# List builder of the adjacency: 16-bit copy of the destination list for row gathers, and shorter row and start arithmetic on the Vector engine

A Trainium2 kernel in raw Bass, reviewed for correctness before it was run.

## The reference

~~~python
import numpy as np
import jax
import jax.numpy as jnp
def _softmax(x, axis=-1):
    return jax.nn.softmax(x, axis=axis)
def _gelu(x):
    return jax.nn.gelu(x, approximate=True)
def _silu(x):
    return jax.nn.silu(x)
def _sigmoid(x):
    return jax.nn.sigmoid(x)
def _layernorm(x, axis=-1, eps=1e-05):
    m = jnp.mean(x, axis=axis, keepdims=True)
    v = jnp.var(x, axis=axis, keepdims=True)
    return (x - m) / jnp.sqrt(v + eps)
def _scatter_add(tgt, idx, src, axis=0):
    return tgt.at[idx].add(src)
def _segment_sum(src, seg, n):
    return jax.ops.segment_sum(src, seg, n)
kernel_name = 'mk_gnn_resnorm_d2_gnn_r16_bc76da'
def setup_inputs(seed: int=0):
    np.random.seed(seed)
    _w = jnp.asarray
    def _rec_inputs():
        import jax
        import jax.numpy as jnp
        _gk = jax.random.key(seed)
        x = -0.0003713 + 1 * jax.random.normal(jax.random.fold_in(_gk, 1), (6250, 128), jnp.float32)
        _s = jax.random.randint(jax.random.fold_in(_gk, 2), (100000,), 0, 6250, jnp.int32)
        _d = jax.random.randint(jax.random.fold_in(_gk, 3), (100000,), 0, 6250, jnp.int32)
        _loop = jnp.arange(6250, dtype=jnp.int32)
        src = jnp.concatenate([_s, _d, _loop])
        dst = jnp.concatenate([_d, _s, _loop])
        _o = jnp.argsort(dst, stable=True)
        src = src[_o]
        dst = dst[_o]
        edge_attr_16 = 0.000254156 + 0.999948 * jax.random.normal(jax.random.fold_in(_gk, 11), (206250, 16), jnp.float32)
        edge_attr_16_n2 = 0.000254156 + 0.999948 * jax.random.normal(jax.random.fold_in(_gk, 12), (206250, 16), jnp.float32)
        return (x, src, dst, edge_attr_16, edge_attr_16_n2)
    x, src, dst, edge_attr_16, edge_attr_16_n2 = _rec_inputs()
    def _L0_gnn_setup():
        import jax, jax.numpy as jnp
        import numpy as np
        N_NODES = 6250
        N_EDGES = 100000
        D = 128
        K = 5
        ALPHA = 0.1
        key = jax.random.key(seed)
        k1, k2, k3 = jax.random.split(key, 3)
        x = jax.random.normal(k1, (N_NODES, D), dtype=jnp.float32)
        edge_index = jax.random.randint(k2, (2, N_EDGES), 0, N_NODES, dtype=jnp.int64)
        weight = jax.random.normal(k3, (D, D), dtype=jnp.float32) * (1.0 / np.sqrt(D))
        bias = jnp.zeros((D,), dtype=jnp.float32)
        return {'x': x, 'edge_index': edge_index, 'weight': weight, 'bias': bias}
    _L0_gnn_all = _L0_gnn_setup()
    _L0_gnn_in = {k: v for k, v in _L0_gnn_all.items() if k in ('weight', 'bias')}
    del _L0_gnn_all
    def _L1_gnn_setup():
        import jax, jax.numpy as jnp
        import numpy as np
        N = 3125
        E = 50000
        D_IN = 128
        SH = 16
        EA = 16
        H = 8
        DQ = 64
        DK = 64
        DV = 128
        HID = 64
        def _conv_per_edge(x_src, edge_attr, edge_sh, Wang, Wlin, W1, b1, W2):
            rad = jax.nn.relu(edge_attr @ W1 + b1) @ W2
            g = edge_sh @ Wang.T
            return x_src * g @ Wlin * rad
        key = jax.random.key(seed)
        ks = jax.random.split(key, 20)
        g = lambda k, shape, fan: jax.random.normal(k, shape, jnp.float32) / np.sqrt(fan)
        return {'node_attr': jax.random.normal(ks[0], (N, D_IN), jnp.float32), 'edge_attr': jax.random.normal(ks[1], (E, EA), jnp.float32), 'edge_sh': jax.random.normal(ks[2], (E, SH), jnp.float32), 'Wq': g(ks[3], (D_IN, DQ), D_IN), 'Wang_k': g(ks[4], (D_IN, SH), SH), 'Wlin_k': g(ks[5], (D_IN, DK), D_IN), 'W1k': g(ks[6], (EA, HID), EA), 'b1k': jnp.zeros((HID,), jnp.float32), 'W2k': g(ks[7], (HID, DK), HID), 'Wang_v': g(ks[8], (D_IN, SH), SH), 'Wlin_v': g(ks[9], (D_IN, DV), D_IN), 'W1v': g(ks[10], (EA, HID), EA), 'b1v': jnp.zeros((HID,), jnp.float32), 'W2v': g(ks[11], (HID, DV), HID), 'Wdot': g(ks[12], (DQ // H, DK // H), DQ // H), 'Wout': g(ks[13], (DV, DV), DV), 'edge_index': jax.random.randint(ks[14], (2, E), 0, N, jnp.int64)}
    _L1_gnn_all = _L1_gnn_setup()
    _L1_gnn_in = {k: v for k, v in _L1_gnn_all.items() if k in ('Wq', 'Wang_k', 'Wlin_k', 'W1k', 'b1k', 'W2k', 'Wang_v', 'Wlin_v', 'W1v', 'b1v', 'W2v', 'Wdot', 'Wout')}
    del _L1_gnn_all
    return {'x': x, 'src': src, 'dst': dst, 'edge_attr_16': edge_attr_16, 'edge_attr_16_n2': edge_attr_16_n2, 'L0_gnn_weight': _L0_gnn_in['weight'], 'L0_gnn_bias': _L0_gnn_in['bias'], 'L1_gnn_Wq': _L1_gnn_in['Wq'], 'L1_gnn_Wang_k': _L1_gnn_in['Wang_k'], 'L1_gnn_Wlin_k': _L1_gnn_in['Wlin_k'], 'L1_gnn_W1k': _L1_gnn_in['W1k'], 'L1_gnn_b1k': _L1_gnn_in['b1k'], 'L1_gnn_W2k': _L1_gnn_in['W2k'], 'L1_gnn_Wang_v': _L1_gnn_in['Wang_v'], 'L1_gnn_Wlin_v': _L1_gnn_in['Wlin_v'], 'L1_gnn_W1v': _L1_gnn_in['W1v'], 'L1_gnn_b1v': _L1_gnn_in['b1v'], 'L1_gnn_W2v': _L1_gnn_in['W2v'], 'L1_gnn_Wdot': _L1_gnn_in['Wdot'], 'L1_gnn_Wout': _L1_gnn_in['Wout']}
def reference(x, src, dst, edge_attr_16, edge_attr_16_n2, L0_gnn_weight, L0_gnn_bias, L1_gnn_Wq, L1_gnn_Wang_k, L1_gnn_Wlin_k, L1_gnn_W1k, L1_gnn_b1k, L1_gnn_W2k, L1_gnn_Wang_v, L1_gnn_Wlin_v, L1_gnn_W1v, L1_gnn_b1v, L1_gnn_W2v, L1_gnn_Wdot, L1_gnn_Wout):
    import jax
    import jax.numpy as jnp
    def _L0_gnn_ref(x, edge_index, weight, bias):
        import jax, jax.numpy as jnp
        import numpy as np
        N_NODES = 6250
        N_EDGES = 100000
        D = 128
        K = 5
        ALPHA = 0.1
        N = x.shape[0]
        loops = jnp.tile(jnp.arange(N, dtype=edge_index.dtype)[None, :], (2, 1))
        ei = jnp.concatenate([edge_index, loops], axis=1)
        ew = jnp.ones((ei.shape[1],), dtype=x.dtype)
        row, col = (ei[0], ei[1])
        deg = jax.ops.segment_sum(ew, col, num_segments=N)
        dinv = jnp.where(deg > 0, jax.lax.rsqrt(deg), 0.0).astype(x.dtype)
        w = dinv[row] * ew * dinv[col]
        def spmm(h):
            return jax.ops.segment_sum(h[col] * w[:, None], row, num_segments=N)
        x_out = x * ALPHA
        h = x
        coef = (1.0 - ALPHA) / K
        for _ in range(K):
            h = spmm(h)
            x_out = x_out + coef * h
        return x_out @ weight.T + bias
    def _L1_gnn_ref(node_attr, edge_attr, edge_sh, Wq, Wang_k, Wlin_k, W1k, b1k, W2k, Wang_v, Wlin_v, W1v, b1v, W2v, Wdot, Wout, edge_index):
        import jax, jax.numpy as jnp
        import numpy as np
        N = 3125
        E = 50000
        D_IN = 128
        SH = 16
        EA = 16
        H = 8
        DQ = 64
        DK = 64
        DV = 128
        HID = 64
        def _conv_per_edge(x_src, edge_attr, edge_sh, Wang, Wlin, W1, b1, W2):
            rad = jax.nn.relu(edge_attr @ W1 + b1) @ W2
            g = edge_sh @ Wang.T
            return x_src * g @ Wlin * rad
        src, dst = (edge_index[0], edge_index[1])
        n = node_attr.shape[0]
        e = src.shape[0]
        q = (node_attr @ Wq).reshape(n, H, DQ // H)
        x_src = node_attr[src]
        k = _conv_per_edge(x_src, edge_attr, edge_sh, Wang_k, Wlin_k, W1k, b1k, W2k).reshape(e, H, DK // H)
        v = _conv_per_edge(x_src, edge_attr, edge_sh, Wang_v, Wlin_v, W1v, b1v, W2v).reshape(e, H, DV // H)
        alpha = jnp.einsum('ehq,qk,ehk->eh', q[dst], Wdot, k)
        amax = jax.ops.segment_max(alpha, dst, num_segments=n)
        ealpha = jnp.exp(alpha - amax[dst])
        denom = jax.ops.segment_sum(ealpha, dst, num_segments=n)
        attn = ealpha / denom[dst]
        out = jax.ops.segment_sum(attn[..., None] * v, dst, num_segments=n)
        return out.reshape(n, DV) @ Wout
    edge_index = jnp.stack([src, dst])
    x = _layernorm(x + _L0_gnn_ref(x, edge_index, L0_gnn_weight, L0_gnn_bias), axis=-1)
    x = _layernorm(x + _L1_gnn_ref(x, edge_attr_16, edge_attr_16_n2, L1_gnn_Wq, L1_gnn_Wang_k, L1_gnn_Wlin_k, L1_gnn_W1k, L1_gnn_b1k, L1_gnn_W2k, L1_gnn_Wang_v, L1_gnn_Wlin_v, L1_gnn_W1v, L1_gnn_b1v, L1_gnn_W2v, L1_gnn_Wdot, L1_gnn_Wout, edge_index), axis=-1)
    return x
_drawn_inputs = setup_inputs
def setup_inputs(seed=0):
    import zlib
    import numpy as np
    out = dict(_drawn_inputs(seed))
    spreads = {'L0_gnn_bias': (0.0, 0.1), 'L1_gnn_b1k': (0.0, 0.1), 'L1_gnn_b1v': (0.0, 0.1)}
    factors = {}
    for name, (base, spread) in spreads.items():
        noise = np.random.default_rng([zlib.crc32(name.encode()), seed]).standard_normal(out[name].shape)
        drawn = base * np.exp(spread * noise) if base else spread * noise
        out[name] = jnp.asarray(drawn.astype(out[name].dtype))
    for name, factor in factors.items():
        out[name] = (out[name] * factor).astype(out[name].dtype)
    return out
~~~

## The kernel before

This version passed the check below.

Parts that the change does not touch are left out, as marked.

~~~python
from contextlib import ExitStack
import numpy as np
import concourse.bass as bass
from concourse import mybir
F32 = mybir.dt.float32
BF16 = mybir.dt.bfloat16
F16 = mybir.dt.float16
I32 = mybir.dt.int32
F8 = mybir.dt.float8e4
FR = mybir.dt.float32r
U8 = mybir.dt.uint8
U16 = mybir.dt.uint16
ALU = mybir.AluOpType
ACT = mybir.ActivationFunctionType
AX = mybir.AxisListType
P = 128
D = 128
DQ = 64
H = 8
EA = 16
HID = 64
GT = 4
GE = GT * P
HOPS = 5
ALPHA = 0.1
EPS = 1e-5
BIG = 2.0 ** 100
ROW = D + 2 * H
EXACT = 63
SLOTS = 64
HI = 32
WT = 8
WE = WT * P
PER = 16
MARK = 2.0 ** -11
BIT_16 = 88
BIT_SIXTEENTH = 24
SPAN = 64
EARLY_PAIRS = 2
LOW = 4
# ... lines 41 to 44 left out
def semaphores(nc, ctx):
    held = {}
    def sem(name):
        if name not in held:
            held[name] = ctx.enter_context(nc.semaphore(name))
        return held[name]
    return sem
def clear_spent(eng, spent):
    nums = sorted(spent)
    while nums:
# ... lines 55 to 58 left out
        del nums[0:n]
    spent.clear()
def first(k):
    return isinstance(k, int) and k == 0
# ... lines 63 to 69 left out
def program(nc, a, out):
    N = a["n_nodes"]
    NB = a["x"].shape[0] // P
    NP = NB * P
    TILES = a["src_cols"].shape[1]
    G = TILES // GT
    TRASH = NP * NB
    halves = [(0, NB // 2), (NB // 2, NB)]
    T_bytes = nc.dram_tensor("adjacency_bytes", [NP, P * SPAN], U8, kind="Internal").ap()
    T_full = nc.dram_tensor("adjacency_full", [(TRASH + WE) * P, 1], F32, kind="Internal").ap()
    parts = {kind: nc.dram_tensor(f"parts_{kind}", [2 * EA, G * GE], F32, kind="Internal").ap()
             for kind in ("sh", "ea")}
    x1_table = nc.dram_tensor("x1_table", [NP, D], F32, kind="Internal").ap()
    q_first = nc.dram_tensor("q_first", [G * GE + -(-NP // GE) * GE, DQ], F32, kind="Internal").ap()
    q_table = nc.dram_tensor("q_table", [NP, DQ], F32, kind="Internal").ap()
    by_place = {name: nc.dram_tensor(f"{name}_in_order", [NP], F32, kind="Internal").ap() for name in ("dinv", "q_place")}
    in_order = {name: nc.dram_tensor(f"{name}_in_order", [NP, D], F32, kind="Internal").ap() for name in ("feats",)}
    neg_table = nc.dram_tensor("neg_table", [a["chain_dst"].shape[1] // 2, 2 * P], F32, kind="Internal").ap()
    keep_table = nc.dram_tensor("keep_table", [a["chain_dst"].shape[1] // 2, 2 * P], F32, kind="Internal").ap()
    same_row = nc.dram_tensor("same_row", [1, G * GE], F32, kind="Internal").ap()
    sums_table = nc.dram_tensor("sums_table", [G * GE, ROW], F32, kind="Internal").ap()
    next_table = nc.dram_tensor("next_table", [a["tile_dst"].shape[1], ROW], F32, kind="Internal").ap()
    def as_matrix(t):
        return t[0:NP * NP, :].rearrange("(d s) o -> d (s o)", s=NP)
    def by_block(t):
        return t.rearrange("(b p) d -> p b d", p=P)
    with ExitStack() as whole:
        def keep(name, shape, dt=F32):
            return whole.enter_context(nc.sbuf_tensor(name, shape, dt))
# ... lines 99 to 109 left out
        fpos = keep("fpos", [P, a["tile_dst"].shape[1]])
        crowded = keep("crowded", [P, 1], I32)
        spent = []
        sem = semaphores(nc, whole)
        with ExitStack() as lists:
            def listed(name, shape, dt=F32):
                return lists.enter_context(nc.sbuf_tensor("lists_" + name, shape, dt))
            coarse = listed("coarse", [P, G], I32)
            node = listed("node", [P, NB])
            node_half = listed("node_half", [P, NB])
            row_cells = 2 * -(-NB // 2)
            rows_by = [listed("below_row", [P, row_cells]), listed("row_raw", [P, row_cells]), listed("row", [P, row_cells]),
                       listed("row_i", [P, row_cells], I32)]
            find_crowded(nc, a, crowded, spent, coarse, node, node_half, rows_by, NB, G)
            build_by_lists(nc, sem, a, T_bytes, crowded, 0, same_row, ident, dinv, first_edge, last_edge, has_edges, coarse, node,
                           node_half, rows_by, NB, NP, G)
        build_adjacency(nc, sem, a, T_full, F32, parts, crowded, 1, q_first, same_row, ident, dinv, first_edge,
                        last_edge, has_edges, NB, NP, G, TRASH)
        locate_edges(nc, a, spent, ident, dinv, first_edge, last_edge, has_edges, by_place, dinv_s, src_s, fpos, q_place,
                     row_first, row_next, neg_table, keep_table, NB, G)
        with nc.sbuf_tensor("feats_hops", [P, NB, D], F32) as feats:
            propagate(nc, sem, a, T_bytes, crowded, 0, parts, q_first, ident, dinv_s, x_res, feats, by_block, NB, G)
            propagate_full(nc, sem, a, as_matrix(T_full), crowded, 1, in_order["feats"], ident, dinv, x_res, feats, by_block, NB, halves)
            first_layer(nc, a, sem, spent, NB, ident, x_res, feats, dinv_s, x1_table, q_first, q_place, q_table, G)
        edge_attention(nc, a, sem, spent, parts, x1_table, src_s, q_first, same_row, neg_table, keep_table, sums_table, ident,
                       fpos, G)
        last_layer(nc, a, sem, spent, sums_table, next_table, x1_table, ident, row_first, row_next, has_edges, x_res, out, NB, N, G)
def find_crowded(nc, a, crowded, spent, coarse, node, node_half, rows_by, NB, G):
    TILES = a["dst"].shape[1] // P
    with ExitStack() as ctx:
        def sb(name, shape, dt=F32):
            return ctx.enter_context(nc.sbuf_tensor("c_" + name, shape, dt))
        dst = sb("dst", [P, TILES], I32)
        later = sb("later", [P, TILES], I32)
        same = sb("same", [P, TILES])
        node_i = sb("node_i", [P, NB], I32)
        signs = [sb(f"signs{n}", [P, G], BF16) for n in range(2)]
        below_row, row_raw, row, row_i = rows_by
        most = sb("most", [P, 1])
        ones = sb("ones", [P, P])
        over = ctx.enter_context(nc.psum_tensor("c_over", [P, 512], F32))
        loaded = ctx.enter_context(nc.semaphore("c_loaded"))
        compared = ctx.enter_context(nc.semaphore("c_compared"))
        joined = ctx.enter_context(nc.semaphore("c_joined"))
        coarse_in = ctx.enter_context(nc.semaphore("c_coarse_in"))
        numbered = ctx.enter_context(nc.semaphore("c_numbered"))
        signed = ctx.enter_context(nc.semaphore("c_signed"))
        found = ctx.enter_context(nc.semaphore("c_found"))
        spent.extend(held.num for held in (loaded, compared, joined, coarse_in, numbered, signed, found))
        block = ctx.enter_context(nc.Block())
        @block.sync
        def _(sp):
            sp.dma_start(dst[:], a["dst"].rearrange("o (p t) -> (o p) t", p=P)).then_inc(loaded, 16)
            sp.dma_start(coarse[:], a["dst_coarse"].to_broadcast([P, G])).then_inc(coarse_in, 16)
            sp.dma_start(later[:], a["dst_later"].rearrange("o (p t) -> (o p) t", p=P)).then_inc(loaded, 16)
        @block.gpsimd
        def _(pool):
            nc.gpsimd.iota(node_i[:], [[P, NB]], base=0, channel_multiplier=1).then_inc(numbered, 1)
        @block.scalar
        def _(act):
            act.wait_ge(compared, 1)
            nc.scalar.activation(signs[1][:, 0:1], ones[:, 0:1], ACT.Sign).then_inc(signed, 1)
            act.wait_ge(coarse_in, 16)
            act.wait_ge(numbered, 3)
            for b in range(2 * EARLY_PAIRS):
                act.wait_ge(signed, b)
                nc.scalar.activation(signs[b % 2][:], coarse[:], ACT.Sign, bias=node_half[:, b:b + 1], scale=-1.0,
                                     accum_out=below_row[:, b:b + 1]).then_inc(signed, 1)
        @block.tensor
        def _(pe):
            pe.wait_ge(compared, 3)
            nc.tensor.matmul(over[:, 0:1], ones[:], most[:], start=True, stop=True).then_inc(joined, 1)
        @block.vector
        def _(dve):
            nc.vector.memset(ones[:], 1.0).then_inc(compared, 1)
            dve.wait_ge(numbered, 1)
            nc.vector.tensor_copy(node[:], node_i[:]).then_inc(numbered, 1)
            dve.wait_ge(numbered, 2)
            nc.vector.tensor_scalar(node_half[:], node[:], -0.5, None, ALU.add).then_inc(numbered, 1)
            dve.wait_ge(loaded, 32)
            nc.vector.tensor_tensor(same[:], dst[:], later[:], ALU.is_equal).then_inc(compared, 1)
            dve.wait_ge(compared, 2)
            nc.vector.tensor_reduce(most[:], same[:], AX.X, ALU.max).then_inc(compared, 1)
            dve.wait_ge(joined, 1)
            nc.vector.tensor_scalar(crowded[:], over[:, 0:1], 0.5, None, ALU.is_gt).then_inc(compared, 1)
            at = slice(0, 2 * EARLY_PAIRS)
            dve.wait_ge(signed, 1 + 2 * EARLY_PAIRS)
            nc.vector.tensor_scalar(row_raw[:, at], below_row[:, at], 0.5, G / 2 - 1.0, ALU.mult, ALU.add).then_inc(found, 1)
            dve.wait_ge(found, 1)
            nc.vector.tensor_scalar(row[:, at], row_raw[:, at], 0.0, None, ALU.max).then_inc(found, 1)
            nc.vector.tensor_scalar(row_i[:, at], row_raw[:, at], 0.0, None, ALU.max).then_inc(found, 1)
            dve.wait_ge(found, 3)
            dve.wait_ge(compared, 4)
def build_by_lists(nc, sem, a, T, flag, value, same_row, ident, dinv, first_edge, last_edge, has_edges, coarse, node,
                   node_half, rows_by, NB, NP, G):
    LW = -(-NB // 2)
    LO = LOW * LW
    HW = HI // 4
    M = -(-NB // 2)
    BATCH = 32
    NBATCH = P // BATCH
    TILE = 16
    STAGE = 64
    LATE = 8192
# ... lines 214 to 220 left out
    with ExitStack() as ctx:
        def sb(name, shape, kind=F32):
            return ctx.enter_context(nc.sbuf_tensor("lists_" + name, shape, kind))
# ... lines 224 to 229 left out
        iota_hi = sb("iota_hi", [P, HW], I32)
        one_byte = sb("one_byte", [P, 2], I32)
        signs = [sb(f"signs{n}", [P, GE], BF16) for n in range(2)]
        below_row, row_raw, row, row_i = rows_by
        below = sb("below", [P, 2 * M])
        inside = sb("inside", [P, 2 * M])
        start = sb("start", [P, 2 * M])
        start_i = sb("start_i", [P, 2 * M], I32)
        count = sb("count", [P, NB])
        rows = [sb(f"rows{s}", [P, 2, GE], I32) for s in range(2)]
        runs = [sb(f"runs{s}", [P, 2, SLOTS, 2], I32) for s in range(2)]
        valid = [sb(f"valid{s}", [P, 2, SLOTS]) for s in range(2)]
        code = [sb(f"code{s}", [P, 2, SLOTS]) for s in range(2)]
# ... lines 243 to 258 left out
        rows_ps = [ctx.enter_context(nc.psum_tensor(f"lists_rows_ps{r}", [P, 2, 512], F32)) for r in range(2)]
        turn_ps = [ctx.enter_context(nc.psum_tensor(f"lists_turn_ps{s}", [P, 512], F32)) for s in range(2)]
        table_ps = [ctx.enter_context(nc.psum_tensor(f"lists_table_ps{s}", [P, 4, P], I32)) for s in range(2)]
# ... lines 262 to 291 left out
        def _(sp):
            def body():
                sp.dma_start(dst_p[:], a["dst"].rearrange("o (p t) -> (o p) t", p=P)).then_inc(cols_in, 16)
                sp.dma_start(old_p[:], a["dst_before"].rearrange("o (p t) -> (o p) t", p=P)).then_inc(cols_in, 16)
                sp.wait_ge(same_set, 1)
# ... lines 297 to 311 left out
        def _(act):
            def body():
                n_signed = [0]
                def sign(src, n, into, b):
                    if n_signed[0] >= 2:
                        act.wait_ge(signed, n_signed[0] - 1)
                    nc.scalar.activation(signs[n_signed[0] % 2][:, 0:n], src, ACT.Sign, bias=node_half[:, b:b + 1],
                                         scale=-1.0, accum_out=into[:, b:b + 1]).then_inc(signed, 1)
                    n_signed[0] += 1
                def count_rows(m):
                    for b in of_pair[m]:
                        sign(coarse[:], G, below_row, b)
                def count_inside(m, par):
                    sign(rows[m % 2][:, par, :], GE, below, of_pair[m][par])
                def evict(t):
# ... lines 327 to 335 left out
                    if at == 0 and g < 3:
                        act.wait_ge(pads_clear, g + 1)
                    spans = staged[g % 3][:, at * half:(at + 1) * half, :].rearrange("q n c -> q (n c)").bitcast(U16)
                    spans = spans.rearrange("q (s r w) -> q s r w", s=2, w=SPAN // 2)
                    nc.scalar.copy(spans[:, :, :, 0:LW],
# ... lines 341 to 356 left out
        def _(pool):
            def body():
                def fetch_rows(m):
                    if m >= EARLY_PAIRS:
                        pool.wait_ge(row_ready, m + 1 - EARLY_PAIRS)
                    for par, b in enumerate(of_pair[m]):
                        nc.gpsimd.indirect_dma_start(
                            rows[m % 2][:, par, :], None, a["dst"].rearrange("o (g e) -> (o g) e", e=GE),
                            bass.IndirectOffsetOnAxis(ap=row_i[:, b:b + 1], axis=0)).then_inc(rows_got[m % 2], 16)
                def fetch_runs(m):
                    pool.wait_ge(start_ready, m + 1)
                    if m >= 2:
                        pool.wait_ge(coded, m - 1)
                    for par, b in enumerate(of_pair[m]):
                        nc.gpsimd.indirect_dma_start(
                            runs[m % 2][:, par, :, :].rearrange("p e two -> p (e two)"), None, a["pairs"],
                            bass.IndirectOffsetOnAxis(ap=start_i[:, b:b + 1], axis=0)).then_inc(runs_got[m % 2], 16)
                fetch_rows(0)
                nc.gpsimd.memset(ones[:], 1.0).then_inc(pool_step, 1)
# ... lines 376 to 410 left out
        def _(dve):
            def body():
# ... lines 413 to 417 left out
                def find_row(m):
                    at = slice(2 * m, 2 * m + len(of_pair[m]))
                    dve.wait_ge(signed, signed_rows[m])
                    chain(nc.vector.tensor_scalar(row_raw[:, at], below_row[:, at], 0.5, G / 2 - 1.0, ALU.mult, ALU.add))
                    chain(nc.vector.tensor_scalar(row[:, at], row_raw[:, at], 0.0, None, ALU.max))
                    nc.vector.tensor_scalar(row_i[:, at], row_raw[:, at], 0.0, None, ALU.max).then_inc(row_ready, 1)
                def find_start(m):
                    at = slice(2 * m, 2 * m + len(of_pair[m]))
                    dve.wait_ge(signed, signed_inside[m])
                    chain(nc.vector.tensor_scalar(inside[:, at], below[:, at], 0.5, GE / 2.0, ALU.mult, ALU.add))
                    chain(nc.vector.scalar_tensor_tensor(out=start[:, at], in0=row[:, at], scalar=float(GE),
                                                         in1=inside[:, at], op0=ALU.mult, op1=ALU.add))
                    nc.vector.tensor_copy(start_i[:, at], start[:, at]).then_inc(start_ready, 1)
                def list_runs(m):
                    s = m % 2
                    dve.wait_ge(runs_got[s], gathered(m))
                    for par, b in enumerate(of_pair[m]):
                        ins = nc.vector.tensor_scalar(valid[s][:, par, :], runs[s][:, par, :, 1], node[:, b:b + 1], 0.0,
                                                      ALU.is_equal, ALU.add, accum_out=count[:, b:b + 1])
                        ins.then_inc(dve_prep, 1)
# ... lines 438 to 442 left out
                    if m >= 2:
                        dve.wait_ge(turned, m - 1)
                    chain(nc.vector.scalar_tensor_tensor(out=code[s][:], in0=valid[s][:], scalar=-float(LATE),
                                                         in1=runs[s][:, :, :, 0], op0=ALU.mult, op1=ALU.add))
                    n = len(of_pair[m])
                    nc.vector.tensor_copy(code[s][:, 0:n, SLOTS - 1],
                                          self_code[:, 2 * m:2 * m + n]).then_inc(coded, 1)
                def decode(m):
                    s = m % 2
                    dve.wait_ge(turned, m + 1)
                    if m >= 2:
                        dve.wait_ge(hot, NBATCH * (m - 1))
                        dve.wait_ge(hot_by_pool, NBATCH * (m - 1))
                    chain(nc.vector.tensor_scalar(ci[s][:], turn_ps[s][:, 0:P], float(LATE), None, ALU.add))
                    nc.vector.tensor_scalar(word_lo[s], ci[s][:], 8, None, ALU.logical_shift_right)
                    nc.vector.tensor_scalar(odd_lo[s][:], ci[s][:], P, 1, ALU.bitwise_and, ALU.logical_shift_right)
# ... lines 459 to 492 left out
                def clear_pads(s):
                    nc.vector.memset(staged[s][:].rearrange("q n c -> q (n c)").bitcast(I32), 0).then_inc(pads_clear, 1)
                chain(nc.vector.tensor_scalar(self_code[:], node[:], -float(LATE), None, ALU.add))
                chain(nc.vector.memset(one_byte[:], 0))
                for half in range(2):
# ... lines 498 to 517 left out
                    if 0 <= m + 1 < M:
                        decode(m + 1)
                chain(nc.vector.tensor_scalar(deg[:], count[:], 1.0, None, ALU.add))
                nc.vector.tensor_copy(aside[:], aside_i[:]).then_inc(fin, 1)
                chain(nc.vector.tensor_scalar(has_edges[:], count[:], 1.0, None, ALU.is_ge))
                dve.wait_ge(fin, 1)
                chain(nc.vector.tensor_tensor(shift[:], start[:, 0:NB], aside[:], ALU.subtract))
                chain(nc.vector.tensor_tensor(shift[:], shift[:], has_edges[:], ALU.mult))
                chain(nc.vector.tensor_tensor(first_edge[:], shift[:], aside[:], ALU.add))
                chain(nc.vector.scalar_tensor_tensor(out=final[:], in0=start[:, 0:NB], scalar=-1.0, in1=count[:],
                                                     op0=ALU.add, op1=ALU.add))
                chain(nc.vector.tensor_scalar(last_edge[:], final[:], 0.0, None, ALU.max))
                dve.wait_ge(rooted, 1)
                chain(nc.vector.reciprocal(dinv[:], root[:]))
# ... lines 532 to 569 left out
def build_adjacency(nc, sem, a, T_flat, dt, parts, flag, value, q_first, same_row, ident, dinv, first_edge, last_edge,
                    has_edges, NB, NP, G, TRASH):
    TILES = G * GT
    NW = TILES // WT
    NBITS = (NP - 1).bit_length()
    BITS = 2 * NBITS
    MARKED = 9
    EDGE = EA * G * GE // P
    CUT = EDGE // (NW // 2)
    T = T_flat[0:NP * NP, :].rearrange("(d s) o -> d (s o)", s=NP)
    tag = "half_" if dt == F16 else "full_"
    with ExitStack() as ctx:
        def sb(name, shape, kind=F32):
            return ctx.enter_context(nc.sbuf_tensor(tag + name, shape, kind))
# ... lines 584 to 636 left out
        equal = [[ctx.enter_context(nc.psum_tensor(tag + f"equal{r}_{c}", [P, 512], F32)) for c in range(2)]
                 for r in range(2)]
        deg_ps = ctx.enter_context(nc.psum_tensor(tag + "deg_ps", [P, 512], F32))
        pre_ps = ctx.enter_context(nc.psum_tensor(tag + "pre_ps", [P, 512], F32))
        col_ps = ctx.enter_context(nc.psum_tensor(tag + "col_ps", [P, 512], F32))
# ... lines 642 to 671 left out
        def _(sp):
            def body():
# ... lines 674 to 676 left out
                sp.dma_start(dst_i[:], a["dst_cols"]).then_inc(cols_in, 16)
                sp.dma_start(dst_p[:], a["dst"].rearrange("o (p t) -> (o p) t", p=P)).then_inc(cols_in, 16)
                sp.dma_start(old_p[:], a["dst_before"].rearrange("o (p t) -> (o p) t", p=P)).then_inc(cols_in, 16)
                sp.wait_ge(same_set, 1)
# ... lines 681 to 684 left out
                def both_keys(edges, s):
                    sp.dma_start(keys[s][0:NBITS, :],
                                 a["src"][:, edges].to_broadcast([NBITS, WE])).then_inc(row_in[s], 16)
                    sp.dma_start(keys[s][NBITS:BITS, :],
                                 a["dst"][:, edges].to_broadcast([NBITS, WE])).then_inc(row_in[s], 16)
                def load_keys(k, s):
                    w = k * 2 + s
# ... lines 692 to 705 left out
        def _(act):
            def body():
                act.wait_ge(zeros_set, 2)
                for b in range(NB):
                    act.dma_start(T[b * P:(b + 1) * P, :], zeros[:, 0:NP]).then_inc(cleared, 16)
                tail = WE // P
                for t in range(tail):
# ... lines 713 to 724 left out
                halve(0)
                def stored(kind, row):
                    rows = parts[kind][row * EA:(row + 1) * EA, :]
                    return rows.rearrange("f e -> (f e)").rearrange("(p c) -> p c", p=P)
                STORES = [[(n, kind, part_n)] for part_n in range(2) for n, kind in enumerate(("sh", "ea"))]
# ... lines 730 to 933 left out
def propagate(nc, sem, a, T, flag, value, parts, q_first, ident, dinv, x_res, feats, by_block, NB, G):
    RING = 4
    WIDE_RING = 3
    AHEAD = WIDE_RING - 1
    SHARE = 32
    STEPS = 2 * NB
    TOTAL = HOPS * STEPS
    GROUPS = P // 2
    COLS = GROUPS * NB
    CHUNK = COLS // 7
# ... lines 944 to 948 left out
    NQ = len(quads)
    EARLY = COLS // P // 4
    ZERO = PER * P
    SPLITS = G * GE // ZERO
    CUT = EA * G * GE // P // SPLITS
    EVERY = 4
    assert EVERY * SPLITS + RING + 8 <= TOTAL
    with ExitStack() as ctx:
        def sb(name, shape, dt=F32):
            return ctx.enter_context(nc.sbuf_tensor(name, shape, dt))
        ring = [sb(f"t_ring{r}", [P, GROUPS, SPAN], U8) for r in range(RING)]
        wide = [sb(f"t_wide{r}", [P, COLS], FR) for r in range(WIDE_RING)]
        U = [sb(f"scaled{p}", [P, NB, D], FR) for p in range(2)]
        HT = sb("summed_t", [D, NB * P])
        W = [sb(f"rescaled{s}", [P, 4, D]) for s in range(2)]
# ... lines 964 to 968 left out
        acc = [ctx.enter_context(nc.psum_tensor(f"acc{c}", [P, 512], F32)) for c in range(7)]
        turned = ctx.enter_context(nc.psum_tensor("turned", [P, 512], F32))
# ... lines 971 to 1238 left out
def propagate_full(nc, sem, a, T, flag, value, in_order, ident, dinv, x_res, feats, by_block, NB, halves):
    STEPS = 2 * NB
    RING = max(r for r in range(1, 8) if STEPS % r == 0)
    TURNS = STEPS // RING
    WIDE = max(b1 - b0 for b0, b1 in halves) * P
# ... lines 1244 to 1247 left out
    NQ = len(quads)
    with ExitStack() as ctx:
        def sb(name, shape, dt=F32):
            return ctx.enter_context(nc.sbuf_tensor("full_" + name, shape, dt))
        ring = [sb(f"t_ring{r}", [P, WIDE]) for r in range(RING)]
        U = sb("scaled", [P, NB, D])
        HT = sb("summed_t", [D, NB * P])
        S1 = [sb(f"with_loop{s}", [P, 4, D]) for s in range(2)]
        dinv2 = sb("dinv2", [P, NB])
        acc = [ctx.enter_context(nc.psum_tensor(f"full_acc{c}", [P, 512], F32)) for c in range(7)]
        spare = ctx.enter_context(nc.psum_tensor("full_spare", [P, 512], F32))
# ... lines 1259 to 1299 left out
        def _(pe):
            def body():
                def hop(k):
# ... lines 1303 to 1320 left out
                    for q, (b, n) in enumerate(quads):
                        if q >= 2 or not first(k):
                            pe.wait_ge(looped, k * NQ + max(q - 1, 0))
                        for j in range(n):
                            tr = nc.tensor.transpose(turned[q % 2][:, j * P:(j + 1) * P],
# ... lines 1326 to 1360 left out
        def _(dve):
            def body():
# ... lines 1363 to 1367 left out
                def hop(k):
# ... lines 1369 to 1374 left out
                    for q, (b, n) in enumerate(quads):
# ... lines 1376 to 1378 left out
                        if q >= 2 or not first(k):
                            dve.wait_ge(s1_added, k * NQ + max(q - 1, 0))
                        nc.vector.tensor_tensor(S1[q % 2][:, 0:n, :],
                                                turned[q % 2][:, 0:n * P].rearrange("p (b d) -> p b d", d=D),
# ... lines 1383 to 1400 left out
def first_layer(nc, a, whole_sem, spent, NB, ident, x_res, feats, dinv, x1_table, q_out, q_place, q_table, G):
    Q = [(b, min(4, NB - b)) for b in range(0, NB, 4)]
    NQ = len(Q)
    with ExitStack() as ctx:
        def sb(name, shape, dt=F32):
            return ctx.enter_context(nc.sbuf_tensor(f"l0_{name}", shape, dt))
        def pair(name, shape):
            return [sb(f"{name}{s}", shape) for s in range(2)]
        def ps(name):
            return ctx.enter_context(nc.psum_tensor(f"l0_{name}", [P, 512], F32))
        def sem(name):
            held = ctx.enter_context(nc.semaphore(f"l0_{name}"))
# ... lines 1413 to 1456 left out
        def _(sp):
# ... lines 1458 to 1461 left out
            for h in range(H):
                e = DQ // H
                sp.dma_start(wdot[h * e:(h + 1) * e, h * e:(h + 1) * e], a["Wdot"]).then_inc(w_in, 16)
            sp.dma_start(mid_dst[:], a["dst"][:, middle:middle + 1].to_broadcast([P, 1])).then_inc(mid_in, 16)
            for q, (b, n) in enumerate(Q):
                sp.wait_ge(normalised, q + 1)
# ... lines 1468 to 1477 left out
        def _(pool):
# ... lines 1479 to 1488 left out
            nc.gpsimd.indirect_dma_start(
                mid_q[:], None, q_table,
                bass.IndirectOffsetOnAxis(ap=mid_ix[:, 0:1], axis=0)).then_inc(mid_got, 16)
        @block.tensor
        def _(pe):
# ... lines 1494 to 1618 left out
def locate_edges(nc, a, spent, ident, dinv, first_edge, last_edge, has_edges, by_place, dinv_s, src_s, fpos, q_place, row_first,
                 row_next, neg_table, keep_table, NB, G):
    N = G // 2
    C = a["chain_dst"].shape[1]
    B = a["tile_dst"].shape[1] // P
    with ExitStack() as ctx:
        def sb(name, shape, dt=F32):
            return ctx.enter_context(nc.sbuf_tensor(f"s_{name}", shape, dt))
# ... lines 1627 to 1643 left out
        turned = [ctx.enter_context(nc.psum_tensor(f"s_turned{c}", [P, 512], F32)) for c in range(4)]
        order_ps = [ctx.enter_context(nc.psum_tensor(f"s_order_ps{n}", [P, 512], F32)) for n in range(2)]
        src_in = ctx.enter_context(nc.semaphore("s_src_in"))
        place_set = ctx.enter_context(nc.semaphore("s_place_set"))
        out_done = [ctx.enter_context(nc.semaphore(f"s_out_done{n}")) for n in range(2)]
        back_in = [ctx.enter_context(nc.semaphore(f"s_back_in{n}")) for n in range(2)]
        ordered_done = ctx.enter_context(nc.semaphore("s_ordered_done"))
        src_set = ctx.enter_context(nc.semaphore("s_src_set"))
        tiles_in = ctx.enter_context(nc.semaphore("s_tiles_in"))
        chain_in = ctx.enter_context(nc.semaphore("s_chain_in"))
        counted = ctx.enter_context(nc.semaphore("s_counted"))
        steps = ctx.enter_context(nc.semaphore("s_steps"))
        small = ctx.enter_context(nc.semaphore("s_small"))
        kept = ctx.enter_context(nc.semaphore("s_kept"))
        stored = ctx.enter_context(nc.semaphore("s_stored"))
        scanned = ctx.enter_context(nc.semaphore("s_scanned"))
        turn_done = ctx.enter_context(nc.semaphore("s_turn_done"))
        copied = ctx.enter_context(nc.semaphore("s_copied"))
# ... lines 1662 to 1764 left out
def edge_attention(nc, a, whole_sem, spent, parts, x1_table, src_ix, q_first, same_row, neg_table, keep_table, sums_table, ident,
                   fpos, G):
    N = G // 2
    BATCH = 4
    before = list(spent)
    spent.clear()
    NBATCH = -(-N // BATCH)
    LAG = 7
    VR = 8
    XR = 3
    K = 2 * GT
    with ExitStack() as ctx:
        def sb(name, shape, dt=F32):
            return ctx.enter_context(nc.sbuf_tensor(f"e_{name}", shape, dt))
        def pair(name, shape, dt=F32):
            return [sb(f"{name}{s}", shape, dt) for s in range(2)]
        def sem(name):
            held = ctx.enter_context(nc.semaphore(f"e_{name}"))
# ... lines 1783 to 1827 left out
        turn_ps = ctx.enter_context(nc.psum_tensor("e_turn_ps", [P, 2, GE], F32))
        ring_ps = [ctx.enter_context(nc.psum_tensor(f"e_ring_ps{s}", [P, 2, GE], F32)) for s in range(2)]
        q_ps = ctx.enter_context(nc.psum_tensor("e_q_ps", [P, GE], F32))
        score_ps = ctx.enter_context(nc.psum_tensor("e_score_ps", [P, 2 * P], F32))
# ... lines 1832 to 1865 left out
        ITERATIONS = range(-1, N + LAG + 1)
        @block.sync
        def _(sp):
# ... lines 1869 to 1879 left out
            for dst, name in ((wlin_k, "Wlin_k"), (wlin_v, "Wlin_v")):
                sp.dma_start(dst[:], a[name]).then_inc(w_in, 16)
            sp.wait_ge(keys_clear, 1)
            for g in range(2):
# ... lines 1884 to 1910 left out
            def load_flags(n):
# ... lines 1912 to 1916 left out
                for dst, table in ((neg, neg_table), (keep, keep_table)):
                    sp.dma_start(dst[s][:, 0:2 * P],
                                 table[rows, :].unsqueeze(1).to_broadcast([2 * K, H, 2 * P])).then_inc(flag_in[s], 16)
            def store(j):
                sp.wait_ge(a_out, j + 1)
# ... lines 1922 to 1929 left out
            for n, cut in enumerate((w_hi, w_lo)):
                for g in range(2):
                    rows = slice(g * 2 * EA, (g + 1) * 2 * EA)
                    sp.dma_start(gate_w[g * 64 + n:(g + 1) * 64:2, g:4:2, :].bitcast(F32),
                                 cut[rows, 0:2 * D].rearrange("r (n d) -> r n d", d=D).bitcast(F32)).then_inc(stacked, 16)
            load(1)
            for i in ITERATIONS:
# ... lines 1937 to 1945 left out
        def _(pool):
# ... lines 1947 to 1964 left out
            for i in range(N):
                if i >= XR:
                    pool.wait_ge(p_xt, i - XR + 1)
                for g in range(2):
                    for t in range(GT):
                        at = group(i, g) * GT + t
                        nc.gpsimd.indirect_dma_start(
                            x_rows[i % XR][:, g * GT + t, :], None, x1_table,
                            bass.IndirectOffsetOnAxis(ap=src_ix[:, at:at + 1], axis=0)).then_inc(x_got[i % XR], 16)
        @block.tensor
        def _(pe):
# ... lines 1976 to 2174 left out
        def _(dve):
# ... lines 2176 to 2237 left out
            def find_most(n):
# ... lines 2239 to 2243 left out
                nc.vector.tensor_tensor_scan(out=top[:], data0=neg[s][:, 0:2 * P], data1=score_ps[:], initial=-BIG,
                                             op0=ALU.add, op1=ALU.max).then_inc(v_top, 1)
                dve.wait_ge(v_top, n + 1)
                if n >= 1:
                    dve.wait_ge(p_wt, n)
                nc.vector.tensor_tensor_scan(out=most[:, ::-1], data0=neg[s][:, 2 * P:0:-1], data1=top[:, ::-1],
                                             initial=-BIG, op0=ALU.add, op1=ALU.max).then_inc(v_most, 1)
                dve.wait_ge(v_most, n + 1)
                if n >= 1:
# ... lines 2253 to 2278 left out
def last_layer(nc, a, whole_sem, spent, sums_table, next_table, x1_table, ident, row_first, row_next, has_edges, x_res, out,
               NB, nodes, G):
    N = G // 2
    Q = [(b, min(4, NB - b)) for b in range(0, NB, 4)]
    NQ = len(Q)
    PARTS = [(b, min(8, NB - b)) for b in range(0, NB, 8)]
    NPARTS = len(PARTS)
    TILES = G * GT
    K = 2 * GT
    HALF = N // 2
    EVEN = HALF - HALF % 16
    assert 0 < EVEN < HALF
    B = next_table.shape[0] // P
    W = B * P
    PART = HALF * GT
    with ExitStack() as ctx:
        def sb(name, shape, dt=F32):
            return ctx.enter_context(nc.sbuf_tensor(f"o_{name}", shape, dt))
        def sem(name):
            return ctx.enter_context(nc.semaphore(f"o_{name}"))
# ... lines 2299 to 2329 left out
        sum_ps = [ctx.enter_context(nc.psum_tensor(f"o_sum_ps{n}", [P, 512], F32)) for n in range(4)]
        head_ps = [ctx.enter_context(nc.psum_tensor(f"o_head_ps{n}", [P, 512], F32)) for n in range(4)]
# ... lines 2332 to 2378 left out
        def _(pool):
# ... lines 2380 to 2391 left out
            for b in range(NB):
                nc.gpsimd.indirect_dma_start(
                    rows[:, b, :], None, sums_table,
                    bass.IndirectOffsetOnAxis(ap=row_first[:, b:b + 1], axis=0)).then_inc(first_got, 16)
            pool.wait_ge(table_out, 16)
            for p, (b0, size) in enumerate(PARTS):
                for b in range(b0, b0 + size):
                    nc.gpsimd.indirect_dma_start(
                        more[:, b, :], None, next_table,
                        bass.IndirectOffsetOnAxis(ap=row_next[:, b:b + 1], axis=0)).then_inc(next_got[p], 16)
        @block.tensor
        def _(pe):
# ... lines 2404 to 2504 left out
        def _(dve):
# ... lines 2506 to 2515 left out
            nc.vector.tensor_tensor_scan(out=top[:], data0=apart[:, 0:TILES], data1=drop[:], initial=-BIG,
                                         op0=ALU.add, op1=ALU.max).then_inc(steps, 1)
            dve.wait_ge(steps, 1)
            dve.wait_ge(const, 4)
            nc.vector.tensor_tensor_scan(out=most[:, TILES - 1::-1], data0=apart[:, TILES:0:-1], data1=top[:, ::-1],
                                         initial=-BIG, op0=ALU.add, op1=ALU.max).then_inc(steps, 1)
            dve.wait_ge(steps, 2)
            nc.vector.tensor_tensor(drop[:], drop[:], most[:, 0:TILES], ALU.subtract).then_inc(steps, 1)
# ... lines 2524 to 2548 left out
            def merge(p):
# ... lines 2550 to 2565 left out
                chain(last)
                nc.vector.tensor_tensor(rows[:, at, 0:D], rows[:, at, 0:D], more[:, at, 0:D], ALU.add).then_inc(merged, 1)
            def measure(q):
                b, n = Q[q]
# ... lines 2570 to 2607 left out
def kernel(**inputs):
# ... lines 2609 to 2613 left out
    padded = -(-n_edges // (2 * WE)) * 2 * WE
    def rows(v, n):
        return np.concatenate([v, np.zeros((n - v.shape[0],) + v.shape[1:], v.dtype)])
    fill = np.full(padded - n_edges, n_nodes, np.int32)
# ... lines 2618 to 2635 left out
    arrays = {
# ... lines 2637 to 2647 left out
        "bit": np.tile(1 << np.arange((np_rows - 1).bit_length(), dtype=np.int32), 2)[:, None],
        "per_bit": (0.5 ** np.tile(np.arange((np_rows - 1).bit_length(), dtype=np.float32), 2))[:, None],
# ... lines 2650 to 2660 left out
    a = {k: nc.dram_tensor(f"in_{k}", x.shape, _mybir.dt.from_np(x.dtype), kind="ExternalInput").ap()
         for k, x in arrays.items()}
    a["n_nodes"] = n_nodes
    out = nc.dram_tensor("out", (n_nodes, D), F32, kind="ExternalOutput").ap()
# ... lines 2665 to 2668 left out
~~~

## The change

The row gathers in `build_by_lists` fetch 512 sorted destinations per node, and 16 bits are enough for a node number. `find_crowded`, which already holds the list in SBUF, therefore converts it to uint16 and stores it in the DRAM tensor `dst_short`. The gathers then read that copy into half-sized `rows` tiles. The row number is kept doubled in `row2`, so that the clamp, the halving to an index and the final `start_i` need one Vector instruction fewer in `find_row` and in `find_start`, while the float `start` is rebuilt once at the end.

~~~diff
--- before.py
+++ after.py
@@ -78,8 +78,9 @@
     T_bytes = nc.dram_tensor("adjacency_bytes", [NP, P * SPAN], U8, kind="Internal").ap()
     T_full = nc.dram_tensor("adjacency_full", [(TRASH + WE) * P, 1], F32, kind="Internal").ap()
     parts = {kind: nc.dram_tensor(f"parts_{kind}", [2 * EA, G * GE], F32, kind="Internal").ap()
              for kind in ("sh", "ea")}
+    dst_short = nc.dram_tensor("dst_short", [1, G * GE], U16, kind="Internal").ap()
     x1_table = nc.dram_tensor("x1_table", [NP, D], F32, kind="Internal").ap()
     q_first = nc.dram_tensor("q_first", [G * GE + -(-NP // GE) * GE, DQ], F32, kind="Internal").ap()
     q_table = nc.dram_tensor("q_table", [NP, DQ], F32, kind="Internal").ap()
     by_place = {name: nc.dram_tensor(f"{name}_in_order", [NP], F32, kind="Internal").ap() for name in ("dinv", "q_place")}
@@ -117,13 +118,12 @@
             coarse = listed("coarse", [P, G], I32)
             node = listed("node", [P, NB])
             node_half = listed("node_half", [P, NB])
             row_cells = 2 * -(-NB // 2)
-            rows_by = [listed("below_row", [P, row_cells]), listed("row_raw", [P, row_cells]), listed("row", [P, row_cells]),
-                       listed("row_i", [P, row_cells], I32)]
-            find_crowded(nc, a, crowded, spent, coarse, node, node_half, rows_by, NB, G)
+            rows_by = [listed("below_row", [P, row_cells]), listed("row2", [P, row_cells]), listed("row_i", [P, row_cells], I32)]
+            find_crowded(nc, a, crowded, spent, coarse, node, node_half, rows_by, dst_short, NB, G)
             build_by_lists(nc, sem, a, T_bytes, crowded, 0, same_row, ident, dinv, first_edge, last_edge, has_edges, coarse, node,
-                           node_half, rows_by, NB, NP, G)
+                           node_half, rows_by, dst_short, NB, NP, G)
         build_adjacency(nc, sem, a, T_full, F32, parts, crowded, 1, q_first, same_row, ident, dinv, first_edge,
                         last_edge, has_edges, NB, NP, G, TRASH)
         locate_edges(nc, a, spent, ident, dinv, first_edge, last_edge, has_edges, by_place, dinv_s, src_s, fpos, q_place,
                      row_first, row_next, neg_table, keep_table, NB, G)
@@ -133,19 +133,20 @@
             first_layer(nc, a, sem, spent, NB, ident, x_res, feats, dinv_s, x1_table, q_first, q_place, q_table, G)
         edge_attention(nc, a, sem, spent, parts, x1_table, src_s, q_first, same_row, neg_table, keep_table, sums_table, ident,
                        fpos, G)
         last_layer(nc, a, sem, spent, sums_table, next_table, x1_table, ident, row_first, row_next, has_edges, x_res, out, NB, N, G)
-def find_crowded(nc, a, crowded, spent, coarse, node, node_half, rows_by, NB, G):
+def find_crowded(nc, a, crowded, spent, coarse, node, node_half, rows_by, dst_short, NB, G):
     TILES = a["dst"].shape[1] // P
     with ExitStack() as ctx:
         def sb(name, shape, dt=F32):
             return ctx.enter_context(nc.sbuf_tensor("c_" + name, shape, dt))
         dst = sb("dst", [P, TILES], I32)
         later = sb("later", [P, TILES], I32)
         same = sb("same", [P, TILES])
+        short = sb("short", [P, TILES], U16)
         node_i = sb("node_i", [P, NB], I32)
         signs = [sb(f"signs{n}", [P, G], BF16) for n in range(2)]
-        below_row, row_raw, row, row_i = rows_by
+        below_row, row2, row_i = rows_by
         most = sb("most", [P, 1])
         ones = sb("ones", [P, P])
         over = ctx.enter_context(nc.psum_tensor("c_over", [P, 512], F32))
         loaded = ctx.enter_context(nc.semaphore("c_loaded"))
@@ -154,15 +155,22 @@
         coarse_in = ctx.enter_context(nc.semaphore("c_coarse_in"))
         numbered = ctx.enter_context(nc.semaphore("c_numbered"))
         signed = ctx.enter_context(nc.semaphore("c_signed"))
         found = ctx.enter_context(nc.semaphore("c_found"))
-        spent.extend(held.num for held in (loaded, compared, joined, coarse_in, numbered, signed, found))
+        dst_in = ctx.enter_context(nc.semaphore("c_dst_in"))
+        shortened = ctx.enter_context(nc.semaphore("c_shortened"))
+        short_out = ctx.enter_context(nc.semaphore("c_short_out"))
+        spent.extend(held.num for held in (loaded, compared, joined, coarse_in, numbered, signed, found, dst_in, shortened,
+                                           short_out))
         block = ctx.enter_context(nc.Block())
         @block.sync
         def _(sp):
-            sp.dma_start(dst[:], a["dst"].rearrange("o (p t) -> (o p) t", p=P)).then_inc(loaded, 16)
+            sp.dma_start(dst[:], a["dst"].rearrange("o (p t) -> (o p) t", p=P)).then_inc(dst_in, 16)
             sp.dma_start(coarse[:], a["dst_coarse"].to_broadcast([P, G])).then_inc(coarse_in, 16)
             sp.dma_start(later[:], a["dst_later"].rearrange("o (p t) -> (o p) t", p=P)).then_inc(loaded, 16)
+            sp.wait_ge(shortened, 1)
+            sp.dma_start(dst_short.rearrange("o (p t) -> (o p) t", p=P), short[:]).then_inc(short_out, 16)
+            sp.wait_ge(short_out, 16)
         @block.gpsimd
         def _(pool):
             nc.gpsimd.iota(node_i[:], [[P, NB]], base=0, channel_multiplier=1).then_inc(numbered, 1)
         @block.scalar
@@ -185,24 +193,25 @@
             dve.wait_ge(numbered, 1)
             nc.vector.tensor_copy(node[:], node_i[:]).then_inc(numbered, 1)
             dve.wait_ge(numbered, 2)
             nc.vector.tensor_scalar(node_half[:], node[:], -0.5, None, ALU.add).then_inc(numbered, 1)
-            dve.wait_ge(loaded, 32)
+            dve.wait_ge(dst_in, 16)
+            nc.vector.tensor_copy(short[:], dst[:]).then_inc(shortened, 1)
+            dve.wait_ge(loaded, 16)
             nc.vector.tensor_tensor(same[:], dst[:], later[:], ALU.is_equal).then_inc(compared, 1)
             dve.wait_ge(compared, 2)
             nc.vector.tensor_reduce(most[:], same[:], AX.X, ALU.max).then_inc(compared, 1)
             dve.wait_ge(joined, 1)
             nc.vector.tensor_scalar(crowded[:], over[:, 0:1], 0.5, None, ALU.is_gt).then_inc(compared, 1)
             at = slice(0, 2 * EARLY_PAIRS)
             dve.wait_ge(signed, 1 + 2 * EARLY_PAIRS)
-            nc.vector.tensor_scalar(row_raw[:, at], below_row[:, at], 0.5, G / 2 - 1.0, ALU.mult, ALU.add).then_inc(found, 1)
+            nc.vector.tensor_scalar(row2[:, at], below_row[:, at], G - 2.0, 0.0, ALU.add, ALU.max).then_inc(found, 1)
             dve.wait_ge(found, 1)
-            nc.vector.tensor_scalar(row[:, at], row_raw[:, at], 0.0, None, ALU.max).then_inc(found, 1)
-            nc.vector.tensor_scalar(row_i[:, at], row_raw[:, at], 0.0, None, ALU.max).then_inc(found, 1)
-            dve.wait_ge(found, 3)
+            nc.vector.tensor_scalar(row_i[:, at], row2[:, at], 0.5, None, ALU.mult).then_inc(found, 1)
+            dve.wait_ge(found, 2)
             dve.wait_ge(compared, 4)
 def build_by_lists(nc, sem, a, T, flag, value, same_row, ident, dinv, first_edge, last_edge, has_edges, coarse, node,
-                   node_half, rows_by, NB, NP, G):
+                   node_half, rows_by, dst_short, NB, NP, G):
     LW = -(-NB // 2)
     LO = LOW * LW
     HW = HI // 4
     M = -(-NB // 2)
@@ -229,15 +238,15 @@
         iota_lo = sb("iota_lo", [P, LW], I32)
         iota_hi = sb("iota_hi", [P, HW], I32)
         one_byte = sb("one_byte", [P, 2], I32)
         signs = [sb(f"signs{n}", [P, GE], BF16) for n in range(2)]
-        below_row, row_raw, row, row_i = rows_by
+        below_row, row2, row_i = rows_by
         below = sb("below", [P, 2 * M])
         inside = sb("inside", [P, 2 * M])
         start = sb("start", [P, 2 * M])
         start_i = sb("start_i", [P, 2 * M], I32)
         count = sb("count", [P, NB])
-        rows = [sb(f"rows{s}", [P, 2, GE], I32) for s in range(2)]
+        rows = [sb(f"rows{s}", [P, 2, GE], U16) for s in range(2)]
         runs = [sb(f"runs{s}", [P, 2, SLOTS, 2], I32) for s in range(2)]
         valid = [sb(f"valid{s}", [P, 2, SLOTS]) for s in range(2)]
         code = [sb(f"code{s}", [P, 2, SLOTS]) for s in range(2)]
         ci = [sb(f"ci{s}", [P, P], I32) for s in range(2)]
@@ -360,9 +369,9 @@
                     if m >= EARLY_PAIRS:
                         pool.wait_ge(row_ready, m + 1 - EARLY_PAIRS)
                     for par, b in enumerate(of_pair[m]):
                         nc.gpsimd.indirect_dma_start(
-                            rows[m % 2][:, par, :], None, a["dst"].rearrange("o (g e) -> (o g) e", e=GE),
+                            rows[m % 2][:, par, :], None, dst_short.rearrange("o (g e) -> (o g) e", e=GE),
                             bass.IndirectOffsetOnAxis(ap=row_i[:, b:b + 1], axis=0)).then_inc(rows_got[m % 2], 16)
                 def fetch_runs(m):
                     pool.wait_ge(start_ready, m + 1)
                     if m >= 2:
@@ -417,18 +426,16 @@
                     dve.wait_ge(dve_prep, done[0])
                 def find_row(m):
                     at = slice(2 * m, 2 * m + len(of_pair[m]))
                     dve.wait_ge(signed, signed_rows[m])
-                    chain(nc.vector.tensor_scalar(row_raw[:, at], below_row[:, at], 0.5, G / 2 - 1.0, ALU.mult, ALU.add))
-                    chain(nc.vector.tensor_scalar(row[:, at], row_raw[:, at], 0.0, None, ALU.max))
-                    nc.vector.tensor_scalar(row_i[:, at], row_raw[:, at], 0.0, None, ALU.max).then_inc(row_ready, 1)
+                    chain(nc.vector.tensor_scalar(row2[:, at], below_row[:, at], G - 2.0, 0.0, ALU.add, ALU.max))
+                    nc.vector.tensor_scalar(row_i[:, at], row2[:, at], 0.5, None, ALU.mult).then_inc(row_ready, 1)
                 def find_start(m):
                     at = slice(2 * m, 2 * m + len(of_pair[m]))
                     dve.wait_ge(signed, signed_inside[m])
                     chain(nc.vector.tensor_scalar(inside[:, at], below[:, at], 0.5, GE / 2.0, ALU.mult, ALU.add))
-                    chain(nc.vector.scalar_tensor_tensor(out=start[:, at], in0=row[:, at], scalar=float(GE),
-                                                         in1=inside[:, at], op0=ALU.mult, op1=ALU.add))
-                    nc.vector.tensor_copy(start_i[:, at], start[:, at]).then_inc(start_ready, 1)
+                    nc.vector.scalar_tensor_tensor(out=start_i[:, at], in0=row2[:, at], scalar=GE / 2.0,
+                                                   in1=inside[:, at], op0=ALU.mult, op1=ALU.add).then_inc(start_ready, 1)
                 def list_runs(m):
                     s = m % 2
                     dve.wait_ge(runs_got[s], gathered(m))
                     for par, b in enumerate(of_pair[m]):
@@ -517,8 +524,9 @@
                         dve.wait_ge(pool_const, 4)
                     if 0 <= m + 1 < M:
                         decode(m + 1)
                 chain(nc.vector.tensor_scalar(deg[:], count[:], 1.0, None, ALU.add))
+                nc.vector.tensor_copy(start[:, 0:NB], start_i[:, 0:NB])
                 nc.vector.tensor_copy(aside[:], aside_i[:]).then_inc(fin, 1)
                 chain(nc.vector.tensor_scalar(has_edges[:], count[:], 1.0, None, ALU.is_ge))
                 dve.wait_ge(fin, 1)
                 chain(nc.vector.tensor_tensor(shift[:], start[:, 0:NB], aside[:], ALU.subtract))
~~~

## The check

The check is the build for the chip, then a run in the instruction-level simulator with its race detector on. The run must end, and the outputs must be finite and agree with the reference within bounds. The ways it can end:

A. it passes
B. a data race: two accesses to the same memory (SBUF, PSUM or DRAM) that nothing orders, a PSUM bank conflict among them
C. a semaphore race: a wait that different increments can meet, or an increment or clear that is not ordered with a wait and can change what the wait sees
D. deadlock or hang: instructions wait on each other for ever, whether the build finds the cycle, the simulator stops, or the run times out
E. NaN or inf turns up in an output or on the way
F. wrong values: finite, but they differ from the reference by more than the check allows
G. a read of memory that was never written or still holds another tile's data, or an access out of bounds
H. the build refuses the kernel: no space, an operand or instruction that the hardware rules do not allow, or a check of the builder such as low-precision accumulation
I. the chip stops the program with an error

## The review, before the run

**`dst_short` (DRAM), new, the largest hazard.** The writer is SP's DMA from `short`, behind `sp.wait_ge(shortened, 1)`. The Vector engine raises `shortened` on the converting copy itself, after `dve.wait_ge(dst_in, 16)`. The readers are Pool's indirect gathers in the next function. SP ends its program with `sp.wait_ge(short_out, 16)`, so all bytes have landed before the block closes. The early `row_i` columns already cross this boundary without a semaphore (`if m >= EARLY_PAIRS` skips the wait), so the block boundary must order the engines. The same wait protects `short` when its SBUF is reused.

**Semaphore counts in `find_crowded`.** `dst` moved from `loaded` to `dst_in`. `loaded` now receives 16 from `later` alone, and the wait is 16. `found` now gets two increments, waited at 1 and 2. `compared` is unchanged: 1 `ones`, 2 `same`, 3 `most`, 4 `crowded`. `signed` reaches 1 + 4 = 5, as waited. There is no cycle: SP waits for the Vector copy, which needs only the first load and the iota. The three new semaphores join `spent`. Clearing and number reuse are partly out of sight, which leaves a small doubt.

**Shapes.** 206250 edges pad to 206848 = 404 × 512 = 128 × 1616, so G = 404. Assuming `a["dst"]` has the padded length, `short` [128, 1616] fills `dst_short` exactly. The gather view is [404, 512], and `row_i` is at most 403. Each gathered row is 1024 contiguous bytes and both sides are uint16, so there is no cast.

**Values in 16 bits.** Destinations run to 6249 and the fill is 6250, so both the conversion and the later read in the `Sign` activation are exact. `coarse` stays int32.

**Row arithmetic.** With c coarse entries below the node, `below_row` is 2c − 404. The old row was max(c − 1, 0). The new `row2` is max(2c − 2, 0), and half of it is the same integer. `start_i` is `row2`·256 + `inside`, equal to the old row·512 + `inside`. All values are integers near 2·10^5, below 2^24, so the fp32 result and the int32 conversion are exact.

**Vector ordering in the loop.** `row2` is chained before `row_i` reads it. `inside` is chained before the fused `start_i`. `start_ready` is raised by the instruction that writes `start_i`, and Pool waits for m + 1. One chain fewer per call is harmless if `chain` counts through `done[0]`, as its wait suggests.

**`rows` reuse.** Only the dtype and source changed. The double buffer and `rows_got` are as before.

**Least trusted place.** `nc.vector.tensor_copy(start[:, 0:NB], start_i[:, 0:NB])` carries no increment, yet `shift` and `final` read `start`. The Trainium skill's page "VectorE: DVE Perf Modes" warns that a same-engine read after write is not safe by program order alone. Here the next instruction, on `aside`, raises `fin`; `has_edges` is then chained, and `dve.wait_ge(fin, 1)` stands before `shift`. Completion of those later instructions covers the earlier copy on the in-order queue. `decode` already leaves `word_lo` without an increment, apparently on the same ground. On the input side, every `start_i` write is finished: the preceding `chain` on `deg` waits for a later instruction, and `list_runs` waited for gathers that follow `start_ready`.

**Uninitialised reads.** `find_start` covers columns 0 to 48 over 25 pairs, exactly NB = 49. Column 49 is never read by the copy.

**Build rules.** int32 to uint16 on a Vector copy, an int32 output from `scalar_tensor_tensor` and a uint16 input to ACT look ordinary. `nc.scalar.copy` already writes uint16 spans. The 3232 bytes per partition for `short` live only in `find_crowded`, and the `rows` tiles shrink by 4 KiB each… 8 KiB to 4 KiB per partition for the pair's two halves together, so space improves later.

Chances: A 86, B 4, C 3, D 1, E 0.5, F 2, G 1, H 2, I 0.5.

Forecast: A.

## The result

The version passed the check. It also gave the right result on a Trainium2 chip.

## An earlier try

An earlier version of this change read memory that it had not written, or went out of bounds:

~~~text
RuntimeError: Attempt to read data for sbuf tensor lists_start_i (id: 47) accessed memory that's potentially conflicting with
  - c_signs0 (line 141, 
~~~

From that version to this one:

~~~diff
--- before.py
+++ after.py
@@ -519,19 +519,19 @@
                         clear_pads(2)
                     if m == 0:
                         dve.wait_ge(cols_in, 32)
                         nc.vector.tensor_tensor(same_f[:], dst_p[:], old_p[:], ALU.is_equal).then_inc(same_set, 1)
                     if m == -1:
                         dve.wait_ge(pool_const, 4)
                     if 0 <= m + 1 < M:
                         decode(m + 1)
                 chain(nc.vector.tensor_scalar(deg[:], count[:], 1.0, None, ALU.add))
-                nc.vector.tensor_copy(start[:], start_i[:])
+                nc.vector.tensor_copy(start[:, 0:NB], start_i[:, 0:NB])
                 nc.vector.tensor_copy(aside[:], aside_i[:]).then_inc(fin, 1)
                 chain(nc.vector.tensor_scalar(has_edges[:], count[:], 1.0, None, ALU.is_ge))
                 dve.wait_ge(fin, 1)
                 chain(nc.vector.tensor_tensor(shift[:], start[:, 0:NB], aside[:], ALU.subtract))
                 chain(nc.vector.tensor_tensor(shift[:], shift[:], has_edges[:], ALU.mult))
                 chain(nc.vector.tensor_tensor(first_edge[:], shift[:], aside[:], ALU.add))
                 chain(nc.vector.scalar_tensor_tensor(out=final[:], in0=start[:, 0:NB], scalar=-1.0, in1=count[:],
                                                      op0=ALU.add, op1=ALU.add))
                 chain(nc.vector.tensor_scalar(last_edge[:], final[:], 0.0, None, ALU.max))
~~~

## Which parts matter

Each of these was run through the same check:

- the change without its part at lines 158 to 189 (from `spent.extend(held.num for held in (loaded, compared, joined, coarse_in`) of the kernel before: read memory that it had not written, or went out of bounds ("RuntimeError: Attempt to read data for DRAM tensor dst_short accessed memory that's uninitialized")

## Why

The version passed the check and gave the right result on the chip.

**The new DRAM tensor.** `dst_short` is filled by one SP transfer from `short` and read by Pool's gathers in the next function. Three steps order it up to the end of the block.

- `dve.wait_ge(dst_in, 16)` holds the Vector copy until `dst` is in.
- `nc.vector.tensor_copy(short[:], dst[:]).then_inc(shortened, 1)` releases SP.
- `sp.wait_ge(short_out, 16)` keeps SP inside the block until the full count has arrived.

The Trainium skill's page "DMA: Bandwidth & Descriptors" says that only the full count of 16 means the data has landed.

The run without lines 158 to 189 removed the conversion, the store and their semaphores together. It failed with "Attempt to read data for DRAM tensor dst_short accessed memory that's uninitialized". So the gathers do depend on this store, and the simulator follows written bytes in DRAM. That run does not show what `sp.wait_ge(short_out, 16)` does alone. Leaving out only that wait was not run.

The crossing from one block to the next is supported by the kernel before, which passed. There too, Pool's first gathers use `row_i` from `find_crowded` with no wait for `m < EARLY_PAIRS`.

**The split of `loaded`.** `dst` now raises `dst_in`, so `loaded` receives 16 from `later` only, and its wait fell from 32 to 16. Had 32 stayed, the Vector engine would have waited for ever (counted, not run). `found` likewise fell from three increments to two, and its last wait fell with it.

**The width of the final copy.** 6250 nodes fill 49 blocks, so NB = 49 and M = 25, and `start` and `start_i` have 2·M = 50 columns. `find_start` writes `slice(2 * m, 2 * m + len(of_pair[m]))`. With 49 blocks the last pair holds one, so column 49 is never written.

The earlier try copied `start[:]` from `start_i[:]`. It stopped on `lists_start_i`, whose bytes could still conflict with `c_signs0` of `find_crowded`. The version at hand differs from it, in the diff shown, only by the slice `0:NB`, and it passes. This pair of runs decides the point.

In the kernel before, `start_i` was made pair by pair from `start`, and the later code that is printed reads only `start[:, 0:NB]`. The printed code thus did not touch the spare column.

**The order around that copy.** It raises no semaphore. The copy into `aside` follows it and raises `fin`; `has_edges` follows, and `dve.wait_ge(fin, 1)` stands before `shift` reads `start`. The Trainium skill's page "VectorE: DVE Perf Modes" names a semaphore or one intervening Vector op as removing the stale read. The race detector accepted the order.

**The numbers.** Padding gives 206848 edges and G = 404. With c coarse entries below a node, `below_row` is 2c − 404, so `row2` is max(2c − 2, 0). That is even, so halving it is exact. `row2` times `GE / 2.0` equals the old row times 512, and `start_i` stays at or below 206848, under 2^24. Keeping the factor `float(GE)` would have doubled the row part of every start (not run). Node numbers and the fill 6250 fit in 16 bits.

**Not settled.** The helper `chain`, the definition of `of_pair` and the clearing of semaphores are wholly or partly in lines left out. For what is left out, the evidence is that the versions before and after passed.

## On a chip

A simulator pass alone would leave open the real timing of the store to `dst_short` before the gathers and of the unsignalled copy into `start`, as well as the engine's own int32-to-uint16 conversion. The reported right result on a Trainium2 chip answers these for that run; that the order holds under every timing rests on the waits in the code, the block boundary and the Vector engine's in-order queue.

## The review in hindsight

The forecast was right. One deciding step was the search for uninitialised reads: "`find_start` covers columns 0 to 48 over 25 pairs, exactly NB = 49. Column 49 is never read by the copy." That is the place where the earlier try failed, and the review closed it by counting columns against the slice. The other was the account of `dst_short`, where removing the store gave the uninitialised read in DRAM; the review named writer, reader and the wait on `short_out`.

It ranked the ordering of the copy into `start` as least trusted. The runs shown point instead to its width, which the review treated in two sentences.

One slip is real. "the `rows` tiles shrink by 4 KiB each" is wrong: a tile of [P, 2, 512] goes from 4 KiB to 2 KiB per partition, and only the two tiles together go from 8 KiB to 4 KiB. The conclusion that space improves is unaffected.

## What to carry to other kernels

When a per-column computation is replaced by one copy over the whole tile, count which columns were ever written: a tile rounded up to pairs can hold a last column that no trip fills, and here the simulator refused to read it. When data moves to a new DRAM copy, find its store, the wait for that store's full count before the first gather, and what holds the gathering engine behind that wait. When a load is moved to its own semaphore, recount every wait on the old one.
